# A change to a kernel

A Trainium2 kernel in raw Bass. Each change is traced through the code before it is run; then its result is given, and at the end why.

## The inputs

From the reference program:

~~~python
kernel_name = 'mk_gnn_preln_d2_gnn_r64_a1a65b'
~~~

The reference program's inputs, by name, type and shape:

~~~text
x: float32 [50000, 96]
src: int32 [12500]
dst: int32 [12500]
edge_attr_96: float32 [12500, 96]
L0_gnn_weight: float32 [3, 96, 96]
L0_gnn_w_ih: float32 [288, 96]
L0_gnn_w_hh: float32 [288, 96]
L0_gnn_b_ih: float32 [288]
L0_gnn_b_hh: float32 [288]
L1_gnn_Wq: float32 [96, 96]
L1_gnn_bq: float32 [96]
L1_gnn_Wk: float32 [96, 96]
L1_gnn_bk: float32 [96]
L1_gnn_We: float32 [96, 96]
L1_gnn_be: float32 [96]
L1_gnn_Wv: float32 [96, 96]
L1_gnn_bv: float32 [96]
~~~

## The kernel

This version passes the check below. Parts that the changes do not touch are left out, as marked.

~~~python
import numpy as np
import concourse.bass as bass
from concourse import mybir
from contextlib import ExitStack, contextmanager
N_NODES = 50000
N_EDGES = 12500
C = 96
ROUNDS = 3
HEADS = 8
HEAD_DIM = C // HEADS
P = 128
J = 3
U = P * J
# ... lines 14 to 16 left out
EDGE_UNITS = -(-N_EDGES // U)
E_TILES = EDGE_UNITS * J
# ... lines 19 to 22 left out
RANK_TILES = 100
# ... lines 24 to 28 left out
RING = 8
# ... lines 30 to 32 left out
ACTF = mybir.ActivationFunctionType
AXX = mybir.AxisListType.X
def wait(eng, sem, value):
    if isinstance(value, int) and value <= 0:
        return
    eng.wait_ge(sem, value)
# ... lines 39 to 52 left out
def exists(i, k, units):
    return not isinstance(i, int) or 0 <= RING * i + k < units
def build(nc, x, src_col, dst_col, dst_next_col, dst_tile, dst_tile_before, dst_back, dst_back_after, src_tab, rank_tab,
# ... lines 56 to 62 left out
    def dense_rows(table, first=0):
        def rows(i, k, w):
            u = RING * i + k
            start = LAST_DENSE_ROW if isinstance(u, int) and first + u == DENSE_UNITS - 1 else (first + u) * U
            return table[bass.ds(start, w * U), :].rearrange("(w p j) c -> p w (j c)", p=P, j=J)
        return rows
# ... lines 69 to 74 left out
    with ExitStack() as ctx:
        def sb(name, shape, dt=F32, stack=ctx):
            return stack.enter_context(nc.sbuf_tensor(name, shape, dt))
        def sem(name, stack=None):
            if stack is None:
                return ctx.enter_context(nc.semaphore(name))
            handle = nc.alloc_semaphore(name=name)
            taken.append(handle)
            return handle
# ... lines 84 to 98 left out
        src_idx = sb("src_idx", [P, E_TILES], I32)
# ... lines 100 to 105 left out
        tile_bias = sb("tile_bias", [RANK_TILES, 1])
        unit_column = sb("unit_column", [RANK_COLS + 1, 2 * EDGE_UNITS - 1])
        backwards = sb("backwards", [P, P])
        runs_back, rows_back = sb("runs_back", [E_TILES, P]), sb("rows_back", [E_TILES, P])
# ... lines 110 to 116 stand in the diff
        out_scattered = sem("out_scattered")
        ALL_TILES = 16 * E_TILES
        def unit_of(buf, u):
            return buf[:, bass.ds(u * J, J)]
        def gather(dest, table, idx, done, done_of=None):
            for t in range(E_TILES):
                yield lambda t=t: nc.gpsimd.indirect_dma_start(dest[:, t] if len(dest.shape) == 3 else dest[:, t:t + 1], None, table, bass.IndirectOffsetOnAxis(ap=idx[:, t:t + 1], axis=0)
                                             ).then_inc(done_of[t] if done_of else done, 16)
        with phase() as st:
            w_t_sb = sb("w_t_sb", [C, ROUNDS, C], stack=st)
            w_ih_sb = sb("w_ih_sb", [C, G3], stack=st)
            b_ih_at = sb("b_ih_at", [C + 1, G3], stack=st)
            dst_next = sb("dst_next", [P, E_TILES], I32, stack=st)
            runs_on = sb("runs_on", [P, E_TILES], stack=st)
# ... lines 131 to 136 left out
            loaded, tabs_loaded, q_made, q_stored = (sem(n, st) for n in ("loaded", "tabs_loaded", "q_made", "q_stored"))
            ones_set, ident_set, column_set, numbered = (sem(n, st) for n in ("ones_set", "ident_set", "column_set", "numbered"))
            step_made, goes_made, goes_stored, back_made = (sem(n, st) for n in ("step_made", "goes_made", "goes_stored", "back_made"))
            fused, fused_out, idx_step = sem("fused", st), sem("fused_out", st), sem("idx_step", st)
# ... lines 141 to 143 left out
            def _(sp):
                for dest, source in ((tab[:], rank_tab), (tab_before[:], rank_tab_before), (src_q[:], src_tab), (tile_dst[:], dst_tile),
                                     (tile_dst_before[:], dst_tile_before), (back_dst[:], dst_back), (back_dst_after[:], dst_back_after)):
                    sp.dma_start(dest, source).then_inc(tabs_loaded, 16)
# ... lines 148 to 153 left out
                ):
                    sp.dma_start(dest, source).then_inc(loaded, 16)
# ... lines 156 to 191 left out
            def _(dve):
# ... lines 193 to 199 left out
                nc.vector.tensor_scalar(tile_step[:, 0:RANK_COLS], tile_step[:, 0:RANK_COLS], 128.0, None, ALU.mult).then_inc(step_made, 1)
                nc.vector.tensor_scalar(tile_step[:, RANK_COLS:], tile_step[:, RANK_COLS:], 0.5, None, ALU.mult).then_inc(step_made, 1)
                dve.wait_ge(numbered, 1)
                dve.wait_ge(back_made, 1)
                nc.vector.tensor_tensor(rows_kept[:], runs_back[:], row_number[:], ALU.mult).then_inc(back_made, 1)
# ... lines 205 to 222 left out
        def stats_to_moments(dve, s, m, step, done):
            nc.vector.tensor_tensor(m[:, MEAN], s[:, :, 1], s[:, :, 4], ALU.add).then_inc(step, 1)
            nc.vector.tensor_tensor(m[:, DELTA], s[:, :, 1], s[:, :, 4], ALU.subtract).then_inc(step, 1)
            nc.vector.tensor_tensor(m[:, VAR], s[:, :, 2], s[:, :, 5], ALU.add).then_inc(step, 1)
            dve.wait_ge(step, done + 3)
            nc.vector.tensor_tensor(m[:, DELTA], m[:, DELTA], m[:, DELTA], ALU.mult).then_inc(step, 1)
            nc.vector.tensor_scalar(m[:, VAR], m[:, VAR], 1.0 / C, EPS, ALU.mult, ALU.add).then_inc(step, 1)
            dve.wait_ge(step, done + 5)
            nc.vector.scalar_tensor_tensor(out=m[:, VAR], in0=m[:, DELTA], scalar=0.25, in1=m[:, VAR],
# ... lines 232 to 253 stand in the diff
            order = [sb(f"order{k}", [RANK_COLS + 1, U], stack=st) for k in range(2)]
            counts = sb("counts", [EDGE_UNITS, U], stack=st)
            found, low, mid, high, place, column = (sb(n, [P, E_TILES], I32, stack=st) for n in ("found", "low", "mid", "high", "place", "column"))
            rows_found, is_dst = (sb(n, [P, E_TILES], stack=st) for n in ("rows_found", "is_dst"))
            apart = [st.enter_context(nc.psum_tensor(f"apart{k}", [P, 512], F32)) for k in range(2)]
            count, small, turned_counts = (st.enter_context(nc.psum_tensor(n, [P, 512], F32)) for n in ("count", "small", "turned_counts"))
            q_loaded = [sem(f"q_loaded{k}", st) for k in range(ASK_RING)]
            side_ones, sided, parted, ordered, counted, decoded, counts_out, counts_turned = (
                sem(n, st) for n in ("side_ones", "sided", "parted", "ordered", "counted", "decoded", "counts_out", "counts_turned"))
            last_back, last_final = (sb(n, [E_TILES, P], stack=st) for n in ("last_back", "last_final"))
            whole_run, carry_in = (sb(n, [E_TILES, 1], stack=st) for n in ("whole_run", "carry_in"))
            tile_ends, carries, one = sb("tile_ends", [1, 2 * E_TILES], stack=st), sb("carries", [1, E_TILES + 1], stack=st), sb("one", [1, 1], stack=st)
            flipped = sb("flipped", [P, E_TILES], stack=st)
            back_step, back_turned = sem("back_step", st), sem("back_turned", st)
            e_t = [sb(f"e_t{k}", [C + 1, U], stack=st) for k in range(E_RING)]
            e_out = [sb(f"e_out{k}", [P, J * C], stack=st) for k in range(E_RING)]
            e_ps = [st.enter_context(nc.psum_tensor(f"e_ps{k}", [P, 512], F32)) for k in range(2)]
            e_loaded = [sem(f"e_loaded{k}", st) for k in range(E_RING)]
            e_stored = [sem(f"e_stored{k}", st) for k in range(E_RING)]
            e_projected, e_copied = sem("e_projected", st), sem("e_copied", st)
            block = st.enter_context(nc.Block())
            @block.sync
            def _(sp):
# ... lines 277 to 283 stand in the diff
                        sp.dma_start(query[slot][:], cols.partition_broadcast(RANK_TILES)).then_inc(q_loaded[slot], 16)
                        sp.dma_start(side[slot][Q_ROW:Q_ROW + 1, :], cols).then_inc(q_loaded[slot], 16)
                for u in range(0, RING, 2):
                    load(u)
# ... lines 288 to 299 stand in the diff
                def compare(v):
                    pe.wait_ge(sided, v + 1)
                    wait(pe, ordered, v - 1)
                    nc.tensor.matmul(apart[v % 2][0:RANK_COLS + 1, 0:U], tile_step[:], side[v % ASK_RING][:], start=True, stop=True).then_inc(parted, 1)
                def add_up(v):
                    pe.wait_ge(ordered, v + 1)
                    nc.tensor.matmul(count[0:EDGE_UNITS, 0:U], unit_column[:, EDGE_UNITS - 1 - v:2 * EDGE_UNITS - 1 - v], order[v % 2][:],
                                     start=v == 0, stop=v == EDGE_UNITS - 1).then_inc(counted, 1)
                def project(v):
                    pe.wait_ge(e_loaded[v % E_RING], 16 * (v // E_RING + 1))
                    wait(pe, e_copied, v - 1)
                    for j in range(J):
                        last = nc.tensor.matmul(e_ps[v % 2][:, C * j:C * (j + 1)], e_t[v % E_RING][:, P * j:P * (j + 1)], w_e_sb[:], start=True, stop=True)
                    last.then_inc(e_projected, 1)
                pe.wait_ge(side_ones, 1)
                for v in range(EDGE_UNITS):
                    compare(v)
                    project(v)
# ... lines 318 to 339 left out
            def _(dve):
# ... lines 341 to 345 left out
                last.then_inc(e_copied, 1)
                nc.vector.memset(one[:], 1.0)
                nc.vector.memset(carries[:], 0.0)
                nc.vector.tensor_tensor_scan(last_back[:], runs_back[:], rows_back[:], 0.0, op0=ALU.mult, op1=ALU.add).then_inc(back_step, 1)
                nc.vector.tensor_reduce(whole_run[:], runs_back[:], axis=AXX, op=ALU.min).then_inc(back_step, 1)
                def carry_over_tiles():
# ... lines 352 to 354 left out
                    nc.vector.tensor_tensor_scan(carries[:, 1:], tile_ends[:, E_TILES:], tile_ends[:, 0:E_TILES], 0.0,
                                                 op0=ALU.mult, op1=ALU.add).then_inc(back_step, 1)
                def scan_with_carry():
# ... lines 358 to 360 left out
                    nc.vector.tensor_tensor_scan(last_final[:], runs_back[:], rows_back[:], carry_in[:], op0=ALU.mult, op1=ALU.add
                                                 ).then_inc(back_step, 1)
                def flip_tiles():
                    dve.wait_ge(back_turned, 3)
                    nc.vector.tensor_copy(flipped[:], small[:, 0:E_TILES]).then_inc(back_step, 1)
                def flip_rows():
                    dve.wait_ge(back_turned, 4)
# ... lines 368 to 377 stand in the diff
                        dve.wait_ge(parted, v + 1)
                        wait(dve, counted, v - 1)
# ... lines 380 to 385 stand in the diff
                    dve.wait_ge(counted, EDGE_UNITS)
                    nc.vector.tensor_scalar(counts[:], count[0:EDGE_UNITS, 0:U], float(RANK_COLS), None, ALU.add).then_inc(counts_out, 1)
                    dve.wait_ge(counts_turned, 1)
                    nc.vector.tensor_copy(found[:].rearrange("p (v j) -> p j v", j=J), turned_counts[:, 0:E_TILES].rearrange("p (j v) -> p j v", j=J)
# ... lines 390 to 396 left out
                    nc.vector.scalar_tensor_tensor(out=place[:], in0=high[:], scalar=float(RANK_COLS), in1=low[:], op0=ALU.mult, op1=ALU.add
                                                   ).then_inc(decoded, 1)
                    dve.wait_ge(decoded, 6)
                    nc.vector.tensor_scalar(place[:], place[:], float(-RANK_COLS - 1), None, ALU.add).then_inc(decoded, 1)
# ... lines 401 to 410 left out
                    nc.vector.tensor_tensor(rows_found[:], rows_found[:], is_dst[:], ALU.mult).then_inc(decoded, 1)
                    dve.wait_ge(decoded, 12)
                    nc.vector.tensor_tensor(src_row[:], rows_found[:], src_idx[:], ALU.add).then_inc(decoded, 1)
                decode_ranks()
                dve.wait_ge(x_rooted, 1)
                nc.vector.reciprocal(x_moment[:, RSTD], x_moment[:, DELTA]).then_inc(x_scaled, 1)
                nc.vector.tensor_scalar(x_moment[:, MEAN], x_moment[:, MEAN], 0.5, None, ALU.mult).then_inc(x_scaled, 1)
                dve.wait_ge(x_scaled, 2)
                nc.vector.scalar_tensor_tensor(out=x_moment[:, SHIFT], in0=x_moment[:, MEAN], scalar=-1.0, in1=x_moment[:, RSTD],
                                               op0=ALU.mult, op1=ALU.mult).then_inc(x_scaled, 1)
# ... lines 421 to 424 left out
            def _(act):
                def load_edges(v):
                    if v < EDGE_UNITS:
                        act.dma_start(e_t[v % E_RING][0:C, :], edge_t[:, v * U:(v + 1) * U]).then_inc(e_loaded[v % E_RING], 16)
                def edges_out(v):
                    act.wait_ge(e_projected, v + 1)
                    wait(act, e_stored[v % E_RING], 16 * (v // E_RING))
                    nc.scalar.copy(e_out[v % E_RING][:], e_ps[v % 2][:, 0:J * C]).then_inc(e_copied, 1)
                    load_edges(v + E_RING)
                    act.wait_ge(e_copied, v + 2)
                    act.dma_start(e_rows[v * P:(v + 1) * P, :], e_out[v % E_RING][:]).then_inc(e_stored[v % E_RING], 16)
# ... lines 436 to 447 stand in the diff
                    act.wait_ge(e_stored[k], 16 * E_SLOTS[k])
            @block.gpsimd
            def _(pool):
                for task in list(pool_round1(pool))[:BESIDE_MOMENTS]:
                    task()
        def gru_phase(name, units, h_source, h_dests, moment=None, fused_w=None, x_source=None, pool_work=None, overlaps=False,
                      edge_norm=False, x_here=None):
            edge, norm = fused_w is not None, moment is not None
            add_input = x_source is not None or x_here is not None
            with phase() as st:
                def ring(what, cols=C):
                    return sb(f"{name}_{what}", [P, RING, J, cols], stack=st)
                def pair_sem(what):
                    return [sem(f"{name}_{what}{k}", st) for k in range(0, RING, 2)]
                h_in = ring("h_in")
# ... lines 463 to 465 left out
                h_t = [sb(f"{name}_h_t{k}", [C + 1, U], stack=st) for k in range(2)]
                if edge:
                    v_in = ring("v_in")
                    v = ring("v_normed") if edge_norm else v_in
                    goes_on = sb(f"{name}_goes_on", [C, RING, U], stack=st)
                    agg_t = [sb(f"{name}_agg_t{k}", [C + 1, U], stack=st) for k in range(2)]
                gates = [st.enter_context(nc.psum_tensor(f"{name}_gates{k}", [P, J, 512], F32)) for k in range(2)]
                turn = st.enter_context(nc.psum_tensor(f"{name}_turn", [P, 512], F32))
                agg_ps = st.enter_context(nc.psum_tensor(f"{name}_agg_ps", [P, 512], F32))
                in_loaded, x_loaded, stored = (pair_sem(s) for s in ("in_loaded", "x_loaded", "stored"))
                turned, h_t_ready, gates_done, rz_ready = (sem(f"{name}_{s}", st) for s in ("turned", "h_t_ready", "gates_done", "rz_ready"))
                mul_done, pre_ready, n_ready, diff_done, zdiff_done, blended = (
                    sem(f"{name}_{s}", st) for s in ("mul_done", "pre_ready", "n_ready", "diff_done", "zdiff_done", "blended"))
                summed, carried, normed_act, normed_dve = (
                    sem(f"{name}_{s}", st) for s in ("summed", "carried", "normed_act", "normed_dve"))
# ... lines 481 to 487 stand in the diff
                def flat(buf, k, w):
                    return buf[:, k:k + w].rearrange("p w j c -> p w (j c)")
                def flat_all(buf, k, w):
                    return buf[:, k:k + w].rearrange("p w j c -> p (w j c)") if edge else flat(buf, k, w)
# ... lines 492 to 494 left out
                def _(sp):
                    def load(i, k):
                        if not exists(i, k, units):
                            return
                        done, w = in_loaded[k // 2], width(i, k, units)
                        sp.dma_start(flat_all(h_in, k, w), h_source(i, k, w)).then_inc(done, 16)
                        if edge:
                            sp.dma_start(flat_all(v_in, k, w), src_h[:, bass.ds((RING * i + k) * J, w * J), :].rearrange("p t c -> p (t c)")
                                         ).then_inc(done, 16)
                            sp.dma_start(goes_on[:, k:k + w].rearrange("p w e -> p (w e)"),
                                         goes_on_row[0:1, bass.ds((RING * i + k) * U, w * U)].partition_broadcast(C)).then_inc(done, 16)
                    def load_x(i, k):
                        if x_source is not None and exists(i, k, units):
                            w = width(i, k, units)
                            sp.dma_start(flat_all(x_in, k, w), x_source(i, k, w)).then_inc(x_loaded[k // 2], 16)
                    def store(i, k):
# ... lines 511 to 515 left out
                        for dest in h_dests:
                            sp.dma_start(dest(i, k, w), flat_all(h_new, k, w)).then_inc(stored[k // 2], 16)
# ... lines 518 to 521 left out
                    def body(i, k):
# ... lines 523 to 525 left out
                        if exists(*prev, units):
                            refill = (prev[0] + 1, prev[1])
                            if x_source is not None and exists(*refill, units):
                                sp.wait_ge(n_and_x, RING * prev[0] + prev[1] + 2)
                                load_x(*refill)
                            store(*prev)
                        if exists(i + 1, k, units):
                            u = RING * i + k
                            if norm:
                                sp.wait_ge(normed_act, u + 2)
# ... lines 536 to 541 stand in the diff
                                if edge:
                                    sp.wait_ge(carried, u + 2)
                            load(i + 1, k)
                    each_unit(sp, units, body)
                    end = units - 1 - (units - 1) % 2
# ... lines 547 to 551 left out
                def _(pool):
                    for task in pool_work(pool) if pool_work is not None else ():
                        task()
                @block.tensor
                def _(pe):
                    def turn_unit(i, k):
                        u = RING * i + k
                        if norm:
# ... lines 560 to 572 stand in the diff
                    turn_unit(0, 0)
                    pe.wait_ge(ones_ready, 1)
                    def body(i, k):
                        u, par = RING * i + k, k % 2
                        pe.wait_ge(h_t_ready, u + 1)
                        if edge:
                            pe.wait_ge(carried, u + 1)
                        nxt = ahead(i, k, 1)
                        if exists(*nxt, units):
                            turn_unit(*nxt)
                        wait(pe, pre_ready if edge else mul_done, u - 1)
                        for j in range(J):
                            last = nc.tensor.matmul(gates[par][:, j, 0:G3], h_t[par][:, P * j:P * (j + 1)], w_h[:],
                                                    start=True, stop=True)
                            if edge:
                                last = nc.tensor.matmul(gates[par][:, j, C:C + G3], agg_t[par][:, P * j:P * (j + 1)],
                                                        fused_w[:], start=False, stop=True, skip_group_check=True)
                        last.then_inc(gates_done, 1)
                    each_unit(pe, units, body)
                @block.scalar
                def _(act):
# ... lines 594 to 600 stand in the diff
                        nc.scalar.activation(n[:, k:k + w], pre_n[:, k:k + w], ACTF.Tanh).then_inc(n_ready, w)
                    def norm_rows(i, k):
                        u = RING * i + k
                        act.wait_ge(in_loaded[k // 2], IN * (i + 1))
                        wait(act, diff_done, u - RING + 1)
                        shift, rstd = unit_of(moment[:, SHIFT], u), unit_of(moment[:, RSTD], u)
                        for j in range(dve_tiles(k), J):
                            last = nc.scalar.activation(h[:, k, j:j + 1, :], h_in[:, k, j:j + 1, :], ACTF.Identity,
                                                        bias=shift[:, j:j + 1], scale=rstd[:, j:j + 1])
                        last.then_inc(normed_act, 1)
                    def norm_edges(i, k):
# ... lines 612 to 622 stand in the diff
                        for k in range(NORM_AHEAD):
                            norm_out(0, k)
                    turned_out(0, 0)
                    def body(i, k):
                        u = RING * i + k
                        nxt = ahead(i, k, 1)
                        if exists(*nxt, units):
                            turned_out(*nxt)
                        act.wait_ge(gates_done, u + 1)
                        wait(act, zdiff_done, u - RING + 1)
                        nc.scalar.activation(rz[:, k], gates[k % 2][:, :, C:G3], ACTF.Sigmoid).then_inc(rz_ready, 1)
                        prev = ahead(i, k, -2 - TANH_STEP)
                        if k % 2 == TANH_STEP and exists(*prev, units):
# ... lines 636 to 645 left out
                def _(dve):
                    for par in range(2):
                        last = nc.vector.memset(h_t[par][C:C + 1, :], 1.0)
                        if edge:
# ... lines 650 to 655 left out
                    def norm_dve(i, k):
                        u = RING * i + k
                        dve.wait_ge(in_loaded[k // 2], IN * (i + 1))
                        wait(dve, diff_done, u - RING + 1)
                        mean, rstd = unit_of(moment[:, MEAN], u), unit_of(moment[:, RSTD], u)
                        for j in range(dve_tiles(k)):
# ... lines 662 to 667 stand in the diff
                        dve.wait_ge(summed, u + 1)
                        wait(dve, carried, u)
                        wait(dve, gates_done, u - 1)
                        nc.vector.tensor_tensor_scan(agg_t[par][0:C, :], goes_on[:, k, :], agg_ps[0:C, 0:U], agg_t[1 - par][0:C, U - 1:U],
                                                     op0=ALU.mult, op1=ALU.add).then_inc(carried, 1)
                        yield
                    def multiply(i, k):
                        u = RING * i + k
                        dve.wait_ge(rz_ready, u + 1)
                        wait(dve, n_ready, u - RING + 1)
                        nc.vector.tensor_tensor(pre_n[:, k], gates[k % 2][:, :, 0:C], rz[:, k, :, 0:C], ALU.mult).then_inc(mul_done, 1)
                    def add_edges(i, k):
                        u = RING * i + k
                        dve.wait_ge(mul_done, u + 1)
                        nc.vector.tensor_tensor(pre_n[:, k], gates[k % 2][:, :, G3:G3 + C], pre_n[:, k], ALU.add).then_inc(pre_ready, 1)
                    def add_bias(i, k):
                        u, w = RING * i + k, width(i, k, units)
                        dve.wait_ge(mul_done, u + w)
                        pre = pre_n[:, k:k + w].rearrange("p w j c -> p (w j) c")
                        nc.vector.tensor_tensor(pre, b_in[:, 0:w * J, :], pre, ALU.add).then_inc(pre_ready, w)
                    def take_diff(i, k):
# ... lines 689 to 695 stand in the diff
                            nc.vector.tensor_tensor(out_, h_, n_, ALU.subtract).then_inc(diff_done, w)
                    def scale_diff(i, k):
                        u, w = RING * i + k, width(i, k, units)
                        dve.wait_ge(diff_done, u + w)
                        z = rz[:, k:k + w, :, C:2 * C]
                        nc.vector.tensor_tensor(diff[:, k:k + w], z, diff[:, k:k + w], ALU.mult).then_inc(zdiff_done, w)
                    def add_x(i, k):
                        u, w = RING * i + k, width(i, k, units)
                        if x_here is not None:
                            n_ = n[:, k:k + w].rearrange("p w j c -> p (w j) c")
                            nc.vector.tensor_tensor(n_, x_here[:, bass.ds(u * J, w * J), :], n_, ALU.add).then_inc(n_and_x, w)
                            return
                        dve.wait_ge(x_loaded[k // 2], 16 * (i + 1))
                        nc.vector.tensor_tensor(n[:, k:k + w], x_in[:, k:k + w], n[:, k:k + w], ALU.add).then_inc(n_and_x, w)
                    def blend(i, k):
                        u, w = RING * i + k, width(i, k, units)
                        dve.wait_ge(zdiff_done, u + w)
                        if add_input:
# ... lines 714 to 722 stand in the diff
                    def body(i, k):
                        nxt, later = ahead(i, k, 1), ahead(i, k, NORM_AHEAD)
                        last, older = ahead(i, k, -2 - k % 2), ahead(i, k, -4 - k % 2)
                        carry = carry_steps(*nxt) if edge and exists(*nxt, units) else iter(())
                        next(carry, None)
                        if edge:
                            if k % 2 == 0 and exists(*older, units):
                                scale_diff(*older)
                            if k % 2 and exists(*older, units):
                                blend(*older)
                            next(carry, None)
                            if k % 2 == 0 and add_input and exists(*older, units):
# ... lines 735 to 740 left out
                        else:
                            multiply(i, k)
                            if k % 2 == 0:
                                if exists(*last, units):
                                    add_bias(*last)
                                if exists(*older, units):
                                    scale_diff(*older)
                                    if add_input:
                                        add_x(*older)
                            else:
                                if exists(*older, units):
# ... lines 752 to 759 stand in the diff
                    if not edge:
                        add_bias(*end)
                    if units % 2:
                        blend(*ahead(*end, -4))
# ... lines 764 to 769 left out
                            add_x(*pair)
                        blend(*pair)
                    dve.wait_ge(blended, units)
        gru_phase("all1", DENSE_UNITS, dense_rows(x), [dense_rows(h_tab[0])], moment=x_moment,
# ... lines 774 to 790 stand in the diff
                dve.wait_ge(e_scaled, 1)
                nc.vector.scalar_tensor_tensor(out=edge_moment[:, SHIFT], in0=edge_moment[:, MEAN], scalar=-0.5, in1=edge_moment[:, RSTD],
                                               op0=ALU.mult, op1=ALU.mult).then_inc(e_scaled, 1)
                dve.wait_ge(e_scaled, 2)
            @block.scalar
            def _(act):
                act.wait_ge(e_step, MOMENT_STEPS)
                nc.scalar.activation(edge_moment[:, DELTA], edge_moment[:, VAR], ACTF.Sqrt).then_inc(e_rooted, 1)
        def edge_sources(i, k, w):
            return dst_h[:, bass.ds((RING * i + k) * J, w * J), :].rearrange("p t c -> p (t c)")
        gru_phase("edge1", EDGE_UNITS, edge_sources, [edge_part(h_tab[0])], fused_w=w_f[0], edge_norm=True)
        def pool_round2(pool):
            yield from gather(src_h, h_tab[0], src_row, got_h[0])
            yield lambda: pool.wait_ge(got_h[0], ALL_TILES)
        gru_phase("all2", DENSE_UNITS, dense_rows(h_tab[0]), [dense_rows(h_tab[1])], pool_work=pool_round2, overlaps=True)
        gru_phase("edge2", EDGE_UNITS, edge_part(h_tab[0]), [edge_part(h_tab[1])], fused_w=w_f[1])
        def pool_round3(pool):
            yield from gather(src_h, h_tab[1], src_row, got_h[1])
            yield lambda: pool.wait_ge(got_h[1], ALL_TILES)
# ... lines 810 to 813 left out
        def pool_x1_dst(pool):
            yield from gather(dst_h, x1_edge, dst_row_idx, got_x1_dst)
            yield lambda: pool.wait_ge(got_x1_dst, ALL_TILES)
        gru_phase("all3b", DENSE_UNITS - FIRST_PART, dense_rows(h_tab[1], FIRST_PART), [dense_rows(out, FIRST_PART)],
                  x_source=dense_rows(x, FIRST_PART), pool_work=pool_x1_dst, overlaps=True)
        with phase() as st:
# ... lines 820 to 823 left out
            NORM_RING = 4
            NORM_AHEAD = NORM_RING - 1
# ... lines 826 to 835 left out
            turn = st.enter_context(nc.psum_tensor("att_turn", [P, 512], F32))
            sums = st.enter_context(nc.psum_tensor("att_sums", [P, 512], F32))
            in_loaded = [sem(f"att_in_loaded{k}", st) for k in range(RING)]
# ... lines 839 to 841 left out
            (dst_seen, src_seen, moment_step, rooted, scaled, s_normed, d_normed, s_turned, d_turned, s_t_ready, h_t_ready, projected, q_ready, kq_done, kqe_done,
             score_summed, clipped, weights_ready, msg_ready, summed, carried, back_done, z_added, z_inverted, mix_done, mixed,
             ones_ready) = (sem(f"att_{n}", st) for n in names)
            block = st.enter_context(nc.Block())
            @block.sync
            def _(sp):
                def load(i, k):
                    if exists(i, k, EDGE_UNITS):
                        sp.dma_start(goes_on[k][:], goes_on_row[0:1, bass.ds((RING * i + k) * U, U)].partition_broadcast(M_COLS)
                                     ).then_inc(in_loaded[k], 16)
                        sp.dma_start(e[k][:], mask_rows(e_rows, i, k)).then_inc(in_loaded[k], 16)
# ... lines 853 to 859 left out
            def _(pool):
# ... lines 861 to 873 left out
                pool.wait_ge(out_scattered, ALL_TILES)
            @block.tensor
            def _(pe):
                pe.wait_ge(ones_ready, 1)
                def turn_sources(i, k):
                    u = RING * i + k
                    pe.wait_ge(s_normed, u + 1)
                    wait(pe, h_t_ready, u)
# ... lines 882 to 891 left out
                def project(i, k, tiles=range(J)):
                    u, par = RING * i + k, k % 2
                    pe.wait_ge(h_t_ready, u + 1)
                    wait(pe, msg_ready, u - 1)
# ... lines 896 to 902 left out
                def sum_edges(i, k):
                    u, par = RING * i + k, k % 2
                    pe.wait_ge(msg_ready, u + 1)
                    wait(pe, mix_done, u)
# ... lines 907 to 920 left out
                def body(i, k):
                    prev, nxt, later = ahead(i, k, -1), ahead(i, k, 1), ahead(i, k, 2)
# ... lines 923 to 938 left out
            def _(act):
                def norm_sources(i, k):
# ... lines 941 to 943 left out
                    wait(act, d_turned, u - NORM_RING + 1)
                    rows_u = unit_of(src_h, u)
                    for j in range(J):
                        m = k * J + j
                        last = nc.scalar.activation(hs[k % NORM_RING][:, j:j + 1, :], rows_u[:, j:j + 1], ACTF.Relu,
                                                    bias=src_moment[:, SHIFT, m:m + 1], scale=src_moment[:, RSTD, m:m + 1])
                    last.then_inc(s_normed, 1)
                def norm_destinations(i, k):
                    u = RING * i + k
                    rows_u, shift, rstd = unit_of(dst_h, u), unit_of(dst_moment[:, SHIFT], u), unit_of(dst_moment[:, RSTD], u)
                    for j in range(J):
                        last = nc.scalar.activation(hd[k % NORM_RING][:, j:j + 1, :], rows_u[:, j:j + 1], ACTF.Relu,
                                                    bias=shift[:, j:j + 1], scale=rstd[:, j:j + 1])
                    last.then_inc(d_normed, 1)
                def root(m, after):
                    act.wait_ge(moment_step, after)
                    nc.scalar.activation(m[:, DELTA], m[:, VAR], ACTF.Sqrt).then_inc(rooted, 1)
                def sources_out(i, k):
                    u = RING * i + k
                    wait(act, projected, u - 1)
                    act.wait_ge(s_turned, u + 1)
                    nc.scalar.copy(hs_t[k % 2][0:C, :], turn[0:C, 0:U]).then_inc(s_t_ready, 1)
                def destinations_out(i, k):
                    u = RING * i + k
                    act.wait_ge(d_turned, u + 1)
                    nc.scalar.copy(hd_t[k % 2][0:C, :], turn[0:C, 0:U]).then_inc(h_t_ready, 1)
# ... lines 970 to 979 left out
                def query(i, k):
                    u = RING * i + k
                    act.wait_ge(projected, u + 1)
                    wait(act, kq_done, u - 1)
                    nc.scalar.activation(q[k % 2][:], projs[k % 2][:, :, 2 * C:3 * C], ACTF.Copy, scale=float(HEAD_DIM) ** -0.5).then_inc(q_ready, 1)
                query(0, 0)
                def body(i, k):
                    u = RING * i + k
                    nxt, later, normed = ahead(i, k, 1), ahead(i, k, 2), ahead(i, k, NORM_AHEAD)
# ... lines 989 to 1005 left out
            def _(dve):
# ... lines 1007 to 1012 left out
                def source_stats(i, k):
                    u = RING * i + k
                    dve.wait_ge(x1_tile_got[k], 16 * J * (i + 1))
                    rows_u = unit_of(src_h, u)
                    for j in range(J):
                        m = k * J + j
                        last = nc.vector.bn_stats(src_stats[:, m:m + 1, :], rows_u[:, j:j + 1])
                    last.then_inc(src_seen, 1)
# ... lines 1021 to 1050 left out
                def destination_stats(i, k):
                    stats_u, rows_u = unit_of(dst_stats, RING * i + k), unit_of(dst_h, RING * i + k)
# ... lines 1053 to 1108 left out
def kernel(x, src, dst, edge_attr_96, L0_gnn_weight, L0_gnn_w_ih, L0_gnn_w_hh, L0_gnn_b_ih, L0_gnn_b_hh,
# ... lines 1110 to 1115 left out
    src, dst, edge = a(src), a(dst), a(edge_attr_96)
# ... lines 1117 to 1166 left out
~~~

## The check

Each version is built for the chip and then run in the instruction-level simulator with its race detector on. The run must end, and the outputs must be finite and agree with the reference within bounds. A version can fail by a data race, a semaphore race, a deadlock, NaN or inf, wrong values, a read of memory that it has not written, or a refusal by the build. The simulator fills memory that was never written with NaN and refuses most reads of bytes that still belong to an earlier tile.

## Change 1, to the kernel above

~~~diff
--- before.py
+++ after.py
@@ -110,7 +110,8 @@
         edge_moment = sb("edge_moment", [P, 5, 2 * E_TILES])
         src_h = sb("src_h", [P, E_TILES, C])
         dst_h = sb("dst_h", [P, E_TILES, C])
-        got_x_src, got_x_dst = sem("got_x_src"), sem("got_x_dst")
+        src_got = [sem(f"src_got{k}") for k in range(RING)]
+        got_x_dst = sem("got_x_dst")
         got_h = [sem(f"got_h{i}") for i in range(ROUNDS - 1)]
         x1_tile_got = [sem(f"x1_tile_got{k}") for k in range(RING)]
         got_x1_dst = sem("got_x1_dst")
@@ -232,22 +233,33 @@
                                            op0=ALU.mult, op1=ALU.add).then_inc(step, 1)
         MEAN, DELTA, VAR, RSTD, SHIFT = range(5)
         MOMENT_STEPS = 6
+        edge_stats = sb("edge_stats", [P, 2 * E_TILES, 6])
+        e_seen = sem("e_seen")
+        def source_stats(dve, u):
+            dve.wait_ge(src_got[u % RING], 16 * J * (u // RING + 1))
+            for t in range(u * J, u * J + J):
+                last = nc.vector.bn_stats(edge_stats[:, t:t + 1], src_h[:, t:t + 1])
+            last.then_inc(e_seen, 1)
         early = ExitStack()
         x_moment = sb("x_moment", [P, 5, DENSE_UNITS * J], stack=early)
         def pool_round1(pool):
-            yield from gather(src_h, x, src_idx, got_x_src)
+            for t, task in enumerate(gather(src_h, x, src_idx, None, [src_got[t // J % RING] for t in range(E_TILES)])):
+                u = t // J
+                if t % J == 0 and u >= RING:
+                    yield lambda u=u: pool.wait_ge(src_got[u % RING], 16 * J * (u // RING))
+                yield task
             yield from gather(dst_h, x, dst_safe, got_x_dst)
-            yield lambda: pool.wait_ge(got_x_src, ALL_TILES)
             yield lambda: pool.wait_ge(got_x_dst, ALL_TILES)
-        BESIDE_MOMENTS = 7 * E_TILES // 10
-        ASK_RING, E_RING = 2, 3
+        BESIDE_MOMENTS = E_TILES + EDGE_UNITS - RING
+        ASK_RING, E_RING, X_RING = 8, 4, 16
+        STATS_EVERY, STATS_LAG, STATS_BESIDE = 4, 20, 24
         E_SLOTS = [len(range(k, EDGE_UNITS, E_RING)) for k in range(E_RING)]
         ASK_EVERY = 4
         BACK_AT = (12, 24, 36, 48)
         with phase() as st:
-            x_rows = sb("x_rows", [P, RING, U * C // P], stack=st)
+            x_rows = sb("x_rows", [P, X_RING, U * C // P], stack=st)
             x_stats = sb("x_stats", [P, DENSE_UNITS * J, 6], stack=st)
-            x_loaded = [sem(f"x_loaded{k}", st) for k in range(0, RING, 2)]
+            x_loaded = [sem(f"x_loaded{k}", st) for k in range(0, X_RING, 2)]
             x_seen, x_step, x_rooted, x_scaled = (sem(n, st) for n in ("x_seen", "x_step", "x_rooted", "x_scaled"))
             query = [sb(f"query{k}", [RANK_TILES, U], stack=st) for k in range(ASK_RING)]
             side = [sb(f"side{k}", [JOIN_ROWS, U], stack=st) for k in range(ASK_RING)]
@@ -277,7 +289,8 @@
                 def load(u):
                     if u < DENSE_UNITS:
                         w = width(u // RING, u % RING, DENSE_UNITS)
-                        sp.dma_start(x_rows[:, u % RING:u % RING + w], dense_rows(x)(u // RING, u % RING, w)).then_inc(x_loaded[u % RING // 2], 16)
+                        slot = u % X_RING
+                        sp.dma_start(x_rows[:, slot:slot + w], dense_rows(x)(u // RING, u % RING, w)).then_inc(x_loaded[slot // 2], 16)
                 def load_query(v):
                     if v < EDGE_UNITS:
                         slot, cols = v % ASK_RING, q_row[0:1, v * U:(v + 1) * U]
@@ -288,12 +301,14 @@
                 sp.wait_ge(side_ones, 1)
                 for v in range(ASK_RING):
                     load_query(v)
+                for u in range(RING, X_RING, 2):
+                    load(u)
                 for u in range(0, DENSE_UNITS, 2):
                     sp.wait_ge(x_seen, min(u + 2, DENSE_UNITS))
-                    load(u + RING)
+                    load(u + X_RING)
                     if u % ASK_EVERY == 2 and u >= 6:
                         v = u // ASK_EVERY - 1
-                        sp.wait_ge(counted, v + 1)
+                        sp.wait_ge(parted, v + 1)
                         load_query(v + ASK_RING)
             @block.tensor
             def _(pe):
@@ -368,10 +383,11 @@
                     nc.vector.tensor_copy(dst_row_idx[:], small[:, 0:E_TILES]).then_inc(back_step, 1)
                 back_tasks = dict(zip(BACK_AT, (carry_over_tiles, scan_with_carry, flip_tiles, flip_rows)))
                 for u in range(DENSE_UNITS):
-                    dve.wait_ge(x_loaded[u % RING // 2], 16 * (u // RING + 1))
+                    slot = u % X_RING
+                    dve.wait_ge(x_loaded[slot // 2], 16 * (u // X_RING + 1))
                     stats_u = unit_of(x_stats, u)
                     for j in range(J):
-                        last = nc.vector.bn_stats(stats_u[:, j:j + 1], x_rows[:, u % RING:u % RING + 1, j * C:(j + 1) * C])
+                        last = nc.vector.bn_stats(stats_u[:, j:j + 1], x_rows[:, slot:slot + 1, j * C:(j + 1) * C])
                     last.then_inc(x_seen, 1)
                     if u % ASK_EVERY == 2:
                         v = u // ASK_EVERY
@@ -380,6 +396,8 @@
                         nc.vector.tensor_scalar(order[v % 2][:], apart[v % 2][0:RANK_COLS + 1, 0:U], 256.0, -1.0, ALU.min, ALU.max).then_inc(ordered, 1)
                     if u in back_tasks:
                         back_tasks[u]()
+                    if u % STATS_EVERY == 0 and 0 <= u - STATS_LAG < STATS_EVERY * STATS_BESIDE:
+                        source_stats(dve, (u - STATS_LAG) // STATS_EVERY)
                 dve.wait_ge(x_seen, DENSE_UNITS)
                 stats_to_moments(dve, x_stats, x_moment, x_step, 0)
                 def decode_ranks():
@@ -436,12 +454,15 @@
                 act.wait_ge(e_copied, 1)
                 for v in range(E_RING):
                     load_edges(v)
+                def take_sides(v):
+                    if v < EDGE_UNITS:
+                        act.wait_ge(q_loaded[v % ASK_RING], 32 * (v // ASK_RING + 1))
+                        nc.scalar.activation(side[v % ASK_RING][0:RANK_TILES, :], query[v % ASK_RING][:], ACTF.Sign, bias=tile_bias[:]).then_inc(sided, 1)
+                for v in range(3):
+                    take_sides(v)
                 for v in range(EDGE_UNITS):
-                    act.wait_ge(q_loaded[v % ASK_RING], 32 * (v // ASK_RING + 1))
-                    nc.scalar.activation(side[v % ASK_RING][0:RANK_TILES, :], query[v % ASK_RING][:], ACTF.Sign, bias=tile_bias[:]).then_inc(sided, 1)
-                    if v:
-                        edges_out(v - 1)
-                edges_out(EDGE_UNITS - 1)
+                    edges_out(v)
+                    take_sides(v + 3)
                 act.wait_ge(x_step, MOMENT_STEPS)
                 nc.scalar.activation(x_moment[:, DELTA], x_moment[:, VAR], ACTF.Sqrt).then_inc(x_rooted, 1)
                 for k in range(E_RING):
@@ -481,7 +502,7 @@
                 ones_ready, n_and_x = sem(f"{name}_ones_ready", st), sem(f"{name}_n_and_x", st)
                 IN = 16 * (1 + 2 * edge)
                 OUT = 16 * len(h_dests)
-                NORM_AHEAD = 2 if edge else 4
+                NORM_AHEAD = 4
                 STORE_LAG = 6 if norm else 2
                 TANH_STEP = 0 if edge else 1
                 block = st.enter_context(nc.Block())
@@ -536,6 +557,7 @@
                                 sp.wait_ge(normed_dve, u + 2)
                             elif edge_norm:
                                 sp.wait_ge(normed_act, u + 2)
+                                sp.wait_ge(normed_dve, u + 2)
                                 sp.wait_ge(carried, u + 2)
                             else:
                                 sp.wait_ge(diff_done, u + 2)
@@ -560,13 +582,15 @@
                             pe.wait_ge(normed_act, u + 1)
                             pe.wait_ge(normed_dve, u + 1)
                         elif edge_norm:
-                            pe.wait_ge(normed_act, u + 1)
+                            pe.wait_ge(normed_dve, u + 1)
                         else:
                             pe.wait_ge(in_loaded[k // 2], IN * (i + 1))
                         for j in range(J):
                             last = nc.tensor.transpose(turn[0:C, P * j:P * (j + 1)], h[:, k, j, :], ident[:])
                         last.then_inc(turned, 1)
                         if edge:
+                            if edge_norm:
+                                pe.wait_ge(normed_act, u + 1)
                             for j in range(J):
                                 last = nc.tensor.transpose(agg_ps[0:C, P * j:P * (j + 1)], v[:, k, j, :], ident[:])
                             last.then_inc(summed, 1)
@@ -594,7 +618,7 @@
                     def turned_out(i, k):
                         u = RING * i + k
                         act.wait_ge(turned, u + 1)
-                        nc.scalar.activation(h_t[k % 2][0:C, :], turn[0:C, 0:U], ACTF.Relu if norm else ACTF.Copy).then_inc(h_t_ready, 1)
+                        nc.scalar.activation(h_t[k % 2][0:C, :], turn[0:C, 0:U], ACTF.Relu if norm or edge_norm else ACTF.Copy).then_inc(h_t_ready, 1)
                     def tanh(i, k):
                         u, w = RING * i + k, width(i, k, units)
                         act.wait_ge(pre_ready, u + w)
@@ -612,11 +636,10 @@
                         u = RING * i + k
                         act.wait_ge(in_loaded[k // 2], IN * (i + 1))
                         wait(act, diff_done, u - RING + 1)
-                        for first, source, dest in ((0, v_in, v), (E_TILES, h_in, h)):
-                            shift, rstd = (unit_of(edge_moment[:, m, first:first + E_TILES], u) for m in (SHIFT, RSTD))
-                            for j in range(J):
-                                last = nc.scalar.activation(dest[:, k, j:j + 1, :], source[:, k, j:j + 1, :], ACTF.Relu,
-                                                            bias=shift[:, j:j + 1], scale=rstd[:, j:j + 1])
+                        shift, rstd = (unit_of(edge_moment[:, m, 0:E_TILES], u) for m in (SHIFT, RSTD))
+                        for j in range(J):
+                            last = nc.scalar.activation(v[:, k, j:j + 1, :], v_in[:, k, j:j + 1, :], ACTF.Relu,
+                                                        bias=shift[:, j:j + 1], scale=rstd[:, j:j + 1])
                         last.then_inc(normed_act, 1)
                     norm_out = norm_edges if edge_norm else norm_rows
                     if norm or edge_norm:
@@ -662,6 +685,15 @@
                             last = nc.vector.tensor_scalar(h[:, k, j:j + 1, :], h_in[:, k, j:j + 1, :], mean[:, j:j + 1], rstd[:, j:j + 1],
                                                            ALU.subtract, ALU.mult)
                         last.then_inc(normed_dve, 1)
+                    def norm_dve_edges(i, k):
+                        u = RING * i + k
+                        dve.wait_ge(in_loaded[k // 2], IN * (i + 1))
+                        wait(dve, diff_done, u - RING + 1)
+                        shift, rstd = (unit_of(edge_moment[:, m, E_TILES:2 * E_TILES], u) for m in (SHIFT, RSTD))
+                        for j in range(J):
+                            last = nc.vector.tensor_scalar(h[:, k, j:j + 1, :], h_in[:, k, j:j + 1, :], rstd[:, j:j + 1], shift[:, j:j + 1],
+                                                           ALU.mult, ALU.add)
+                        last.then_inc(normed_dve, 1)
                     def carry_steps(i, k):
                         u, par = RING * i + k, k % 2
                         dve.wait_ge(in_loaded[k // 2], IN * (i + 1))
@@ -689,7 +721,7 @@
                         u, w = RING * i + k, width(i, k, units)
                         dve.wait_ge(n_ready, u + w)
                         out_, h_, n_ = (b[:, k:k + w].rearrange("p w j c -> p (w j) c") for b in (diff, h, n))
-                        if norm:
+                        if norm or edge_norm:
                             nc.vector.scalar_tensor_tensor(out=out_, in0=h_, scalar=0.0, in1=n_, op0=ALU.max, op1=ALU.subtract
                                                            ).then_inc(diff_done, w)
                         else:
@@ -714,9 +746,10 @@
                             dve.wait_ge(n_and_x, u + w)
                         dve.wait_ge(stored[k // 2], OUT * i + 1)
                         nc.vector.tensor_tensor(h_new[:, k:k + w], n[:, k:k + w], diff[:, k:k + w], ALU.add).then_inc(blended, w)
-                    if norm:
+                    norm_h = norm_dve_edges if edge_norm else norm_dve
+                    if norm or edge_norm:
                         for k in range(NORM_AHEAD):
-                            norm_dve(0, k)
+                            norm_h(0, k)
                     if edge:
                         for _ in carry_steps(0, 0):
                             pass
@@ -752,8 +785,8 @@
                                     blend(*older)
                                 if exists(*last, units):
                                     take_diff(*last)
-                        if norm and exists(*later, units):
-                            norm_dve(*later)
+                        if (norm or edge_norm) and exists(*later, units):
+                            norm_h(*later)
                     each_unit(dve, units, body)
                     end = ahead(0, 0, units - 1 - (units - 1) % 2)
                     older = ahead(*end, -2)
@@ -774,17 +807,17 @@
                   pool_work=lambda pool: list(pool_round1(pool))[BESIDE_MOMENTS:], overlaps=True)
         early.close()
         with phase() as st:
-            edge_stats = sb("edge_stats", [P, 2 * E_TILES, 6], stack=st)
-            e_seen, e_step, e_rooted, e_scaled = (sem(n, st) for n in ("e_seen", "e_step", "e_rooted", "e_scaled"))
+            e_step, e_rooted, e_scaled = (sem(n, st) for n in ("e_step", "e_rooted", "e_scaled"))
             block = st.enter_context(nc.Block())
             @block.vector
             def _(dve):
-                for n, (rows, got) in enumerate(((src_h, got_x_src), (dst_h, got_x_dst))):
-                    dve.wait_ge(got, ALL_TILES)
-                    for t in range(E_TILES):
-                        last = nc.vector.bn_stats(edge_stats[:, n * E_TILES + t:n * E_TILES + t + 1], rows[:, t:t + 1])
-                    last.then_inc(e_seen, 1)
-                dve.wait_ge(e_seen, 2)
+                for u in range(STATS_BESIDE, EDGE_UNITS):
+                    source_stats(dve, u)
+                dve.wait_ge(got_x_dst, ALL_TILES)
+                for t in range(E_TILES):
+                    last = nc.vector.bn_stats(edge_stats[:, E_TILES + t:E_TILES + t + 1], dst_h[:, t:t + 1])
+                last.then_inc(e_seen, 1)
+                dve.wait_ge(e_seen, EDGE_UNITS + 1)
                 stats_to_moments(dve, edge_stats, edge_moment, e_step, 0)
                 dve.wait_ge(e_rooted, 1)
                 nc.vector.reciprocal(edge_moment[:, RSTD], edge_moment[:, DELTA]).then_inc(e_scaled, 1)
~~~

### Trace

1. Hunks in order:
 - `got_x_src` becomes eight `src_got[k]`.
 - `edge_stats`, `e_seen` and `source_stats` move out to the context; `pool_round1` gains waits; `BESIDE_MOMENTS`, `ASK_RING` 2→8, `E_RING` 3→4, `X_RING` 16, `STATS_*`; `x_rows` and `x_loaded` grow.
 - SP: slot index `u % X_RING`, extra loads, and the wait before `load_query` moves from `counted` to `parted`.
 - DVE: new slots, and `source_stats` inside the x loop.
 - ACT: `take_sides` runs three units ahead of `edges_out`.
 - gru phase: `NORM_AHEAD` 4; in edge1 `v` is normalised on ACT and `h` on DVE, with Relu moved to `turned_out` and `take_diff`.
 - Edge-statistics phase: only the remaining source units, then the destination tiles.

2. Sizes: U = 384, EDGE_UNITS = ceil(12500/384) = 33, E_TILES = 99. Dense units are 131, from 50000/384. `BESIDE_MOMENTS` = 99 + 33 − 8 = 124. Do exactly the source tasks fall before index 124? `pool_round1` yields 99 gathers plus one wait each for u = 8..32, which is 25. That sums to 124, so index 124 is the first destination gather, as intended.

3. `src_got`: unit u adds 3·16 = 48 to slot u%8. Unit 8 is issued after `src_got[0]` ≥ 48, and unit 32 after ≥ 192. DVE waits 48·(u//8+1): 48 for unit 0, 144 for unit 16, 240 for unit 32. Can a later unit's partial increments fill an earlier wait? The Trainium skill's DMA page warns of that for two DMAs in flight on one semaphore. Here Pool holds the next unit of a slot until the previous one is whole, so each wait needs all of its own 48. Tiles of one unit share a semaphore, but the full sum is awaited.

4. Statistics schedule: DVE runs `source_stats` at u = 20, 24, ..., 112, units 0..23. The later phase runs 24..32, then one increment for the destinations. `e_seen` reaches 33 + 1 = 34 = `EDGE_UNITS + 1`. Pool's gathers wait only on Pool's own DMAs, so DVE cannot be locked out by a cycle.

5. x ring: pairs load slots 0..15. `x_loaded[slot // 2]` must reach 16·(u//16+1): 16 at u = 0, 80 at u = 64, 144 at u = 130 (slot 2, width 1). The refill `load(u + 16)` follows `x_seen` ≥ u+2, so both reads of the pair are finished.

6. Query ring: at u = 6, v = 0, SP waits `parted` ≥ 1 and loads query 8 into slot 0. Readers of the old slot are the Sign activation and the compare matmul. `compare(0)` waits `sided` ≥ 1, and `parted` fires on its completion, so both readers are covered. The last refill is query 32 at u = 102 after `parted` ≥ 25. The ones rows of the eight `side` buffers are set in lines left out.

7. ACT order. Before: Sign(v), then `edges_out(v-1)`. Now: Sign 0, 1, 2, then `edges_out(0)`, Sign 3, `edges_out(1)`, Sign 4. What did the old interleaving order besides `side`? PE runs `compare(v)` before `project(v)`, and `compare(v)` waits `sided` ≥ v+1. Formerly Sign(v) stood behind `edges_out(v-2)`, which ends with `act.wait_ge(e_copied, v + 2)` for its own v, so its PSUM copy had completed.

8. PSUM ring `e_ps[v % 2]`: `project(2)` writes e_ps0, which `edges_out(0)` reads by `nc.scalar.copy(e_out[0][:], e_ps[0][:, 0:J * C])`. The direct guard is `wait(pe, e_copied, v - 1)`, which for v = 2 is ≥ 1. Who supplies that 1? DVE's `last.then_inc(e_copied, 1)` before the loop, which ACT consumes as `act.wait_ge(e_copied, 1)`. The count after copy v is therefore v+2, as `act.wait_ge(e_copied, v + 2)` confirms. Freeing the bank for `project(2)` would need value 2. The direct guard is one short.

9. Does another wait order copy(0) before `project(2)`?
 - `sided` ≥ 3: all three Signs now precede `edges_out(0)`. No.
 - `ordered` ≥ 1: DVE's step on apart0, which depends on `parted` and `counted`, not on ACT's copy.
 - `e_loaded[2]` ≥ 16: issued in the initial `load_edges` loop. No.
 - `counted` is PE's own work.
 - `x_seen` and `q_loaded` depend on loads, DVE and PE's signals (`parted`, `counted` and the back turns).

 For a middle trip, v = 16: Sign(16) stands behind `edges_out(13)`, `e_copied` ≥ 15 is met after copy 13, and `e_loaded[0]` for unit 16 comes from `edges_out(12)`. Copy 14, the reader of e_ps0, stays unordered. The last, v = 32, likewise lacks copy 30. Thus the matmul write and the ScalarE read touch the same bank with nothing between them. The Trainium skill's PSUM page says such a pair is not arbitrated: it raises `PSUM_COLLISION` when simultaneous and needs a semaphore guard.

10. Could left-out PE lines 318 to 339 close this? The visible `compare(2)` then `project(2)` sequence has only the waits above; the only place for another is `add_up` and the back turns from earlier trips. The printed definitions of those wait on `ordered`, and DVE's printed tasks wait on PE's turns, none on ACT's copies. Those lines are not printed in full.

11. SBUF ring `e_t` with four slots: unit v+4 loads after `e_projected` ≥ v+1, closed. `e_out` slot v waits `e_stored` ≥ 16·(v//4), closed.

12. edge1: `h` is rstd·h_in + shift, with Relu after the transpose and `ALU.max` with 0.0 in `take_diff`; values agree. PE waits `normed_dve` before turning `h` and `normed_act` before turning `v`. SP's refill waits both. `norm_h` for u+4 waits `diff_done` ≥ u−3, which earlier DVE pairs supply. The pointer scalars are [P, 1] fp32 in SBUF, legal for VectorE.

13. Space: the moments phase grows by about 35 KB, and its visible tensors come to about 160 KB. Later phases gain 4752 bytes of `edge_stats`; their full total cannot be formed. No refusal follows from the printed lines.

14. Ranking: rings, counts and edge1 arithmetic hold. The unguarded access is `project(v)` over `e_ps[v % 2]` against ACT's copy v−2, present from v = 2 on. DVE's pacing may keep the two apart in time, yet no semaphore orders them. A data race on PSUM is forecast, with any space refusal only a remote possibility.

Verdict before the run: it fails with a data race (chance of passing: 13 in 100).

### Result

The version failed with a data race.

~~~text
PsumBankConflict: PSUM bank conflict (core 0): Activation READ(e_ps0) and the earlier PE WRITE(e_ps0) both use PSUM bank 5, partitions 0-31, and nothing orders them: the earlier instruction is PE instruction #17 and engine Activation is only synchronized with PE instructions through #7.
Prior Instruction I-431 :  PE Matmult out=[dt.float32@e_ps0_set+96:[[512, 128], [1, 96]]] in=[dt.float32@w_e_sb_set:[[96, 97], [1, 96]], dt.float32@e_t2_set+128:[[384, 97], [1, 128]]] start_tensor_calc=True stop_tensor_calc=True tile_size=(128, 128) tile_position=(0, 0) 
Current Instruction I-1549 : ACT TensorCopy wait:S[e_projected]>=1 out=[dt.float32@e_out0_set:[[288, 128], [1, 288]]] in=[dt.float32@e_ps0_set:[[512, 128], [1, 288]]]  update:S[e_copied]++1
~~~

## Trying a fix

Steps 8 and 9 found it. PE #17, writing `e_ps0` at offset 96 from `e_t2`, is `project(2)` at j = 1; the Activation read after `e_projected` >= 1 is copy 0. The guard must count DVE's initial increment: v, rather than v - 1.

~~~diff
--- before.py
+++ after.py
@@ -323,5 +323,5 @@
                 def project(v):
                     pe.wait_ge(e_loaded[v % E_RING], 16 * (v // E_RING + 1))
-                    wait(pe, e_copied, v - 1)
+                    wait(pe, e_copied, v)
                     for j in range(J):
                         last = nc.tensor.matmul(e_ps[v % 2][:, C * j:C * (j + 1)], e_t[v % E_RING][:, P * j:P * (j + 1)], w_e_sb[:], start=True, stop=True)
~~~

Copy v - 2 raises `e_copied` to v, so `project(v)` now follows the last reader of its bank. No cycle appears: `edges_out(v - 2)` needs only Signs up to v and `e_projected` >= v - 1, both obtainable before `project(v)`. Units 0 and 1 need nothing beyond DVE's start. Buffer sizes and counts stay unchanged. The remaining risk is a fault in edge1 or in left-out lines that this stop hid. Chance of passing: 87 in 100.

The patched version passed the check.

The run confirms the repair: with `wait(pe, e_copied, v)` the patched version passed the check; it was not run on a chip. The patch cures the fault and keeps the whole change; it gives up only the unsafe overlap of `project(v)` with copy v - 2. One word in the forecast is too narrow: `edges_out(v - 2)` needs not "only" those two waits, since `wait(act, e_stored[v % E_RING], 16 * (v // E_RING))` also stands there. It rests on ACT's own earlier stores, so still no cycle appears.

## Why change 1 failed

The message reports a PE write and an Activation read on one PSUM bank and the same partitions, with nothing to order them. Such a pair must be ordered by a wait, directly or through other instructions. The kernel before the change had the same short guard. There Sign(2) stood behind `edges_out(0)`, and compare(2), which waits for Sign(2), precedes project(2), so copy 0 was complete in time.

A chip would be exposed too (not run). The Trainium skill's PSUM page says simultaneous accesses are not arbitrated, raise `PSUM_COLLISION` and mostly return wrong data to readers. A write landing wholly before the copy would replace unit 0's result.

The trace in hindsight. The forecast was right. Steps 7 to 9 decided it: the old Sign order, a guard one short, and no other wait.

Step 10 rested on left-out PE lines; the message settles that doubt, since nothing ordered the pair. Its words on printed definitions that wait on `ordered` hold for `add_up` alone: no definition of a back turn on PE is printed. Step 6 left the ones rows of `side` to unprinted lines, and step 13 could not form the later space total. The patched version passed with only the guard changed, so the check found no fault in either, nor in the gather counts, the x ring or the edge1 rewrite.

To carry over. When a change lets one engine issue its signals further ahead of its buffer reads, recount every direct guard on the reused buffers, in PSUM or SBUF, including any initial increment of its semaphore, because the old issue order may have supplied the missing one.
